# Setup of the constant tiles ones_left and kcat row 96: block fills moved from Pool to the Vector engine, reviewed with the prologue around it

A Trainium2 kernel in raw Bass, reviewed for correctness before it was run.

## The reference

~~~python
import numpy as np
import jax
import jax.numpy as jnp
def _softmax(x, axis=-1):
    return jax.nn.softmax(x, axis=axis)
def _gelu(x):
    return jax.nn.gelu(x, approximate=True)
def _silu(x):
    return jax.nn.silu(x)
def _sigmoid(x):
    return jax.nn.sigmoid(x)
def _layernorm(x, axis=-1, eps=1e-05):
    m = jnp.mean(x, axis=axis, keepdims=True)
    v = jnp.var(x, axis=axis, keepdims=True)
    return (x - m) / jnp.sqrt(v + eps)
def _scatter_add(tgt, idx, src, axis=0):
    return tgt.at[idx].add(src)
def _segment_sum(src, seg, n):
    return jax.ops.segment_sum(src, seg, n)
kernel_name = 'mk_flamingo_gated_d1_seqx_r2_7b05c7'
def setup_inputs(seed: int=0):
    np.random.seed(seed)
    _w = jnp.asarray
    def _rec_inputs():
        import jax
        import jax.numpy as jnp
        _rk = jax.random.key(seed)
        x = 7.22e-05 + 1 * jax.random.normal(jax.random.fold_in(_rk, 1), (4, 2048, 512), jnp.float32)
        _lenS = 2048 - jax.random.randint(jax.random.fold_in(_rk, 7), (4,), 0, max(1, 2048 // 4) + 1, jnp.int32)
        _lenS2 = 154 - jax.random.randint(jax.random.fold_in(_rk, 8), (4,), 0, max(1, 154 // 4) + 1, jnp.int32)
        _ctx_1024P = jax.random.normal(jax.random.fold_in(_rk, 11), (4, 16, 512), jnp.float32)
        _ctx_1024c = jax.random.dirichlet(jax.random.fold_in(_rk, 511), 0.3 * jnp.ones((16,), jnp.float32), (4, 154))
        _ctx_1024t = jnp.einsum('bsk,bkd->bsd', _ctx_1024c, _ctx_1024P)
        _ctx_1024t = _ctx_1024t * jax.lax.rsqrt(jnp.mean(jnp.square(_ctx_1024t)) + 1e-12) * 0.953939
        ctx_1024 = 4.14335e-05 + 0.999786 * (_ctx_1024t + 0.3 * jax.random.normal(jax.random.fold_in(_rk, 611), (4, 154, 512), jnp.float32))
        _g = jax.random.normal(jax.random.fold_in(_rk, 9001), (2, 1), jnp.float32)
        _g = jnp.sign(_g) * jnp.maximum(jnp.abs(_g), 1.0) + (_g == 0) * 1.0
        g_xattn = _g[0]
        g_ffn = _g[1]
        return (x, ctx_1024, g_xattn, g_ffn)
    x, ctx_1024, g_xattn, g_ffn = _rec_inputs()
    def _L0_xattn_setup():
        import jax, jax.numpy as jnp
        import numpy as np
        N_EMBD = 512
        N_HEAD = 16
        key = jax.random.key(seed)
        ks = jax.random.split(key, 8)
        C = N_EMBD
        s = 1.0 / np.sqrt(C)
        return {'x': jax.random.normal(ks[0], (8, 512, C), jnp.float32), 'encoder_output': jax.random.normal(ks[1], (8, 288, C), jnp.float32), 'Wq': jax.random.normal(ks[2], (C, C), jnp.float32) * s, 'bq': jnp.zeros((C,), jnp.float32), 'Wkv': jax.random.normal(ks[3], (2 * C, C), jnp.float32) * s, 'bkv': jnp.zeros((2 * C,), jnp.float32), 'Wo': jax.random.normal(ks[4], (C, C), jnp.float32) * s, 'bo': jnp.zeros((C,), jnp.float32)}
    _L0_xattn_all = _L0_xattn_setup()
    _L0_xattn_in = {k: v for k, v in _L0_xattn_all.items() if k in ('Wq', 'bq', 'Wkv', 'bkv', 'Wo', 'bo')}
    del _L0_xattn_all
    def _L0_ffn_setup():
        import jax, jax.numpy as jnp
        import numpy as np
        EXP_W, MAN_W = (4, 3)
        EXP_MAC, MAN_MAC = (5, 10)
        B, S, D = (8, 1024, 512)
        H = 4 * D
        def float_quantize(x, exp, man):
            bias = 2 ** (exp - 1) - 1
            min_exp = 1 - bias
            max_val = (2.0 - 2.0 ** (-man)) * 2.0 ** bias
            ax = jnp.abs(x)
            e = jnp.floor(jnp.log2(jnp.where(ax > 0, ax, 1.0)))
            e = jnp.maximum(e, float(min_exp))
            scale = jnp.exp2(e - man)
            q = jnp.round(x / scale) * scale
            q = jnp.where(jnp.abs(q) > max_val, jnp.sign(x) * jnp.inf, q)
            return jnp.where(ax == 0, x, q)
        key = jax.random.key(seed)
        k = jax.random.split(key, 5)
        return {'x': jax.random.normal(k[0], (B, S, D), dtype=jnp.float32), 'w1': jax.random.normal(k[1], (H, D), dtype=jnp.float32) * 0.02, 'b1': jax.random.normal(k[2], (H,), dtype=jnp.float32) * 0.02, 'w2': jax.random.normal(k[3], (D, H), dtype=jnp.float32) * 0.02, 'b2': jax.random.normal(k[4], (D,), dtype=jnp.float32) * 0.02}
    _L0_ffn_all = _L0_ffn_setup()
    _L0_ffn_in = {k: v for k, v in _L0_ffn_all.items() if k in ('w1', 'b1', 'w2', 'b2')}
    del _L0_ffn_all
    return {'x': x, 'ctx_1024': ctx_1024, 'g_xattn': g_xattn, 'g_ffn': g_ffn, 'L0_xattn_Wq': _L0_xattn_in['Wq'], 'L0_xattn_bq': _L0_xattn_in['bq'], 'L0_xattn_Wkv': _L0_xattn_in['Wkv'], 'L0_xattn_bkv': _L0_xattn_in['bkv'], 'L0_xattn_Wo': _L0_xattn_in['Wo'], 'L0_xattn_bo': _L0_xattn_in['bo'], 'L0_ffn_w1': _L0_ffn_in['w1'], 'L0_ffn_b1': _L0_ffn_in['b1'], 'L0_ffn_w2': _L0_ffn_in['w2'], 'L0_ffn_b2': _L0_ffn_in['b2']}
def reference(x, ctx_1024, g_xattn, g_ffn, L0_xattn_Wq, L0_xattn_bq, L0_xattn_Wkv, L0_xattn_bkv, L0_xattn_Wo, L0_xattn_bo, L0_ffn_w1, L0_ffn_b1, L0_ffn_w2, L0_ffn_b2):
    import jax
    import jax.numpy as jnp
    def _L0_xattn_ref(x, encoder_output, Wq, bq, Wkv, bkv, Wo, bo):
        import jax, jax.numpy as jnp
        import numpy as np
        N_EMBD = 512
        N_HEAD = 16
        B, T, C = x.shape
        I = encoder_output.shape[1]
        H, D = (N_HEAD, C // N_HEAD)
        q = jnp.einsum('btc,oc->bto', x, Wq) + bq
        kv = jnp.einsum('bic,oc->bio', encoder_output, Wkv) + bkv
        k, v = (kv[..., :C], kv[..., C:])
        q = q.reshape(B, T, H, D).transpose(0, 2, 1, 3)
        k = k.reshape(B, I, H, D).transpose(0, 2, 1, 3)
        v = v.reshape(B, I, H, D).transpose(0, 2, 1, 3)
        att = jnp.einsum('bhtd,bhid->bhti', q, k) * (1.0 / np.sqrt(D))
        att = jax.nn.softmax(att, axis=-1)
        y = jnp.einsum('bhti,bhid->bhtd', att, v)
        y = y.transpose(0, 2, 1, 3).reshape(B, T, C)
        return jnp.einsum('btc,oc->bto', y, Wo) + bo
    def _L0_ffn_ref(x, w1, b1, w2, b2):
        import jax, jax.numpy as jnp
        import numpy as np
        EXP_W, MAN_W = (4, 3)
        EXP_MAC, MAN_MAC = (5, 10)
        B, S, D = (8, 1024, 512)
        H = 4 * D
        def float_quantize(x, exp, man):
            bias = 2 ** (exp - 1) - 1
            min_exp = 1 - bias
            max_val = (2.0 - 2.0 ** (-man)) * 2.0 ** bias
            ax = jnp.abs(x)
            e = jnp.floor(jnp.log2(jnp.where(ax > 0, ax, 1.0)))
            e = jnp.maximum(e, float(min_exp))
            scale = jnp.exp2(e - man)
            q = jnp.round(x / scale) * scale
            q = jnp.where(jnp.abs(q) > max_val, jnp.sign(x) * jnp.inf, q)
            return jnp.where(ax == 0, x, q)
        h = jax.nn.relu(jnp.einsum('bsd,hd->bsh', x, w1) + b1)
        hq = float_quantize(h, EXP_W, MAN_W)
        wq = float_quantize(w2, EXP_W, MAN_W)
        bq = float_quantize(b2, EXP_MAC, MAN_MAC)
        out = jnp.einsum('bsh,dh->bsd', hq, wq) + bq
        out = float_quantize(out, EXP_MAC, MAN_MAC)
        return out
    x = x + jnp.tanh(g_xattn[0]) * _L0_xattn_ref(_layernorm(x, axis=-1), ctx_1024, L0_xattn_Wq, L0_xattn_bq, L0_xattn_Wkv, L0_xattn_bkv, L0_xattn_Wo, L0_xattn_bo)
    x = x + jnp.tanh(g_ffn[0]) * _L0_ffn_ref(_layernorm(x, axis=-1), L0_ffn_w1, L0_ffn_b1, L0_ffn_w2, L0_ffn_b2)
    return x
_drawn_inputs = setup_inputs
def setup_inputs(seed=0):
    import zlib
    import numpy as np
    out = dict(_drawn_inputs(seed))
    spreads = {'L0_xattn_bq': (0.0, 0.498), 'L0_xattn_bkv': (0.0, 0.1), 'L0_xattn_bo': (0.0, 0.1)}
    factors = {'L0_ffn_b1': 4.458, 'L0_ffn_b2': 3.458}
    for name, (base, spread) in spreads.items():
        noise = np.random.default_rng([zlib.crc32(name.encode()), seed]).standard_normal(out[name].shape)
        drawn = base * np.exp(spread * noise) if base else spread * noise
        out[name] = jnp.asarray(drawn.astype(out[name].dtype))
    for name, factor in factors.items():
        out[name] = (out[name] * factor).astype(out[name].dtype)
    return out
~~~

## The kernel before

This version failed with a data race:

~~~text
RaceCondition: Serialization hazard (Pool instruction with Q7 core 0 writing SBUF partitions 32-47 then Pool instruction with Q7 core 2 writing SBUF partitions 32-47): the earlier instruction is Pool instruction #11 and engine Pool is only synchronized with Pool instructions through #9 when the current instruction issues; two Q7 cores both reading, or both writing, the same 16 SBUF partitions at the same time can corrupt data and hang the Pool engine (seen on trn2 hardware). Make the Pool engine wait for the earlier instruction's completion before it issues the current one.
Earlier instruction:
I-18508 :  PL Memset out=[dt.float16@ones_left_set+4128:[[128, 26], [1, 32]]] mode=Const constant=15360 
Current instruction:
I-18513 :  PL TensorScalarPtr wait:S[ln1_stats]>=1 out=[dt.float32@rs1_set:[[8, 128], [1, 1]]] in=[dt.float32@mv1_set+1:[[8, 128], [1, 1]], 0.00001, 0.0000152587890625] op0=AluOpType.add reverse0=False op1=AluOpType.mult reverse1=False apply_transpose=False is_tensor_scalar_addr=False is_scalar_tensor_tensor=False is_tensor_tensor_scan=False negate_second_output=False  update:S[ln1_var]++1
~~~

Parts that the change does not touch are left out, as marked.

~~~python
from contextlib import ExitStack
import concourse.bass as bass
from concourse import mybir
F32 = mybir.dt.float32
F16 = mybir.dt.float16
F8 = mybir.dt.float8e4
U32 = mybir.dt.uint32
ALU = mybir.AluOpType
ACT = mybir.ActivationFunctionType
AX = mybir.AxisListType
ABSMAX = bass.bass_isa.ReduceOp.absmax
P = 128
C = 512
KT = C // P
NH, DH = 16, 32
GH = P // DH
HID = 2048
HT = HID // P
TILES = 4
CHUNK = TILES * P
DMA = 16
STACK = 3
PASSES = ((0, 0), (0, 1), (1, 0))
XS = 256.0
LN_EPS = 1e-5
TINY = 1e-30
PROB_LOG = 4.1588830833596715
SHIFT = 2.0 ** 14
Q_LOG, K_LOG = 10, 12
PERIOD = 28
XLOAD_AT = [-40, -38, -36, -34]
LN1_STAT_AT = [-33, -30, -27, -24]
LN1_APPLY_AT = [-32, -29, -26, -23]
XSPLIT_AT = [-31, -28, -25, -22]
XTURN_AT = [-30, -27, -24, -21]
Q_AT = [-12, -10, -8, -6]
STACK_AT = [-8, -2]
MAX_AT = [-10, -9, -8, -7, -6, -5, -4, -3, 2, 3, 4, 5, 6, 7, 8, 9]
SHIFT_AT = [-3, 9]
KBLK_AT = [-18]
KST_AT = [-16, -2]
VBLK_AT = [1]
LEFT_AT = [0, 7, 14, 21]
MAIN_AT = [7 * m + 1 + h for m in range(KT) for h in range(GH)]
VALUE_AT = [7, 14, 21, 28]
SPLIT_Y_AT = [9, 16, 23, 30]
RELOAD_AT = [28, 29, 30, 31]
RESID_AT = [30, 31, 32, 33]
O_AT = [33, 34, 35, 36]
LN2_AT = [34, 35, 36, 37]
X2TURN_AT = [35, 36, 37, 38]
HIDDEN_AT = [41, 42, 43, 45, 47, 49, 51, 52, 53, 54, 55, 56, 57, 58, 59, 60]
FFN_AT = [65, 66, 67, 68]
STORE_AT = [66, 67, 68, 69]
FIRST, LAST = -10, 70
LATE_KV = {6: 1, 7: 2, 8: 3, 9: 4, 10: 5, 11: 6, 12: 8}
WO_AT = {"mag": 2, "scale": 3, "hi": 3, "lo": 4}
# ... lines 58 to 64 left out
def build(nc, x, ctx_t, g_xattn, g_ffn, wq_t, bq, wk_t, bk, wv_t, bv, wo_t, bo, w1_t, b1, w2_t, b2, out):
    NB, NK = ctx_t.shape[2], ctx_t.shape[3]
    NCH = x.shape[0] // CHUNK
    CPB = NCH // NB
    LEFT = NK - P
    KW = P + DH
    HALF = NB // 2 * NK
    HK = 2 * NK
    x_dram = x.rearrange("(n p) d -> n p d", p=P)
    out_dram = out.rearrange("(n p) d -> n p d", p=P)
    with ExitStack() as es:
        def sb(name, shape, dt):
            return es.enter_context(nc.sbuf_tensor(name, shape, dt))
        def sem(name):
            return es.enter_context(nc.semaphore(name))
# ... lines 80 to 82 left out
        wo = sb("wo", [P, 2, KT, C], F16)
        kst = sb("kst", [P, 2, KT, NB * NK], F16)
        kcat = sb("kcat", [P, NH, KW], F16)
        kblk = sb("kblk", [P, KT, GH * NK], F16)
        vmain = sb("vmain", [P, NB, 2, C], F16)
        vleft = sb("vleft", [P, 2, C], F16)
        vblk = sb("vblk", [P, 2, KT, P], F16)
        ones = sb("ones", [P, DH], F16)
        ones_left = sb("ones_left", [P, P], F16)
        qstack = sb("qstack", [P, NH, CHUNK], F16)
        qparts = sb("qparts", [P, 2, KT, CHUNK], F16)
# ... lines 94 to 137 left out
        WKV = 2 * KT * C
        CTX = KT * NB * NK
        wk = w1_flat[:, 0:WKV].rearrange("p (a k n) -> p a k n", a=2, k=KT)
        wv = w1_flat[:, WKV:2 * WKV].rearrange("p (a k n) -> p a k n", a=2, k=KT)
        ctx = w1_flat[:, 2 * WKV:2 * WKV + 2 * CTX].rearrange("p (a k n) -> p a k n", a=2, k=KT)
        ctx_left = w1_flat[:, 2 * WKV + 2 * CTX:2 * WKV + 2 * CTX + 2 * KT * NB * LEFT].rearrange(
            "p (a k n) -> p a k n", a=2, k=KT)
        ctx32 = qstack[:].rearrange("p h t -> p (h t)").bitcast(F32)[:, 0:CTX]
        kv_stage = yT[:].rearrange("p a k t -> p (a k t)").bitcast(F32)
        bv32 = xn2[:]
        def bank(name):
            return es.enter_context(nc.psum_tensor(name, [P, 512], F32))
        m_ps = es.enter_context(nc.psum_tensor("m_ps", [P, 2, 512], F32))
# ... lines 151 to 178 left out
        w2_in = [sem(f"w2_in{n}") for n in range(4)]
        zeroed, cleared = sem("zeroed"), sem("cleared")
        chain = sem("chain")
        mags, amaxed, scaled, gate_done = sem("mags"), sem("amaxed"), sem("scaled"), sem("gate_done")
# ... lines 183 to 186 left out
        KV_JOBS = ([("k", m, 0) for m in range(KT)] + [("left", 0, 0), ("v", 0, 0)]
                   + [("k", m, 1) for m in range(KT)] + [("v", b, 0) for b in range(1, NB)])
        EARLY = KT + 2
# ... lines 190 to 217 left out
        def kv_parts(n):
# ... lines 219 to 221 left out
            if kind == "v":
                return [vmain[:, m, a, :] for a in range(2)], P, C
            return [vleft[0:NB * LEFT, a, :] for a in range(2)], NB * LEFT, C
        block = es.enter_context(nc.Block())
        @block.sync
        def _(sp):
# ... lines 228 to 250 left out
            def q_stack(c, pair):
# ... lines 252 to 255 left out
                for g in range(GH):
                    for r in range(STACK):
                        sp.dma_start(qstack[DH * r:DH * r + DH, 8 * pair + g:8 * pair + 8:GH, :],
                                     qparts[DH * g:DH * g + DH, r // 2, 2 * pair:2 * pair + 2, :]
                                     ).then_inc(stack_in[pair], DMA)
            def shift_row(c, pair):
# ... lines 262 to 268 left out
            def keys_diagonal(b, k):
                if b:
                    sp.wait_ge(scored, b * CPB * 16)
                else:
                    sp.wait_ge(kv_lo, KT)
                    sp.wait_ge(cleared, 1)
                if b == 2:
                    sp.wait_ge(kv_lo, EARLY + KT)
                for h in range(GH):
                    sp.dma_start(kblk[DH * h:DH * h + DH, :, h * NK:(h + 1) * NK],
                                 kst[DH * h:DH * h + DH, 0, :, b * NK:(b + 1) * NK]).then_inc(kblk_in, DMA)
            def keys_stacked(b, pair):
                if b:
                    lifted_before(b * CPB, pair)
                for g in range(GH):
                    for r in range(STACK):
                        sp.dma_start(kcat[DH * r:DH * r + DH, 8 * pair + g:8 * pair + 8:GH, 0:NK],
                                     kst[DH * g:DH * g + DH, r % 2, 2 * pair:2 * pair + 2, b * NK:(b + 1) * NK]
                                     ).then_inc(kcat_in[pair], DMA)
            def values_diagonal(b, k):
# ... lines 289 to 292 left out
                for h in range(GH):
                    for a in range(2):
                        sp.dma_start(vblk[DH * h:DH * h + LEFT, a, :, DH * h:DH * h + DH],
                                     vleft[LEFT * b:LEFT * b + LEFT, a, :].rearrange("p (m h d) -> p m h d", m=KT, h=GH)[:, :, h, :]
                                     ).then_inc(vblk_in, DMA)
            def reload(c, t):
# ... lines 299 to 356 left out
        def _(pe):
# ... lines 358 to 378 left out
            def keys_values(n):
# ... lines 380 to 391 left out
                elif kind == "v":
                    product(dst[:], lambda a, k: ctx[:, a, k, m * NK:m * NK + P],
                            lambda b, k: wv[:, b, k, :], KT).then_inc(kv_done, 1)
                else:
                    product(dst[0:NB * LEFT, :],
                            lambda a, k: ctx_left[:, a, k, :],
                            lambda b, k: wv[:, b, k, :], KT).then_inc(kv_done, 1)
# ... lines 399 to 426 left out
            def lift_left(c, m):
                lift_ready(c, m, 0)
                dst = s_ps[unit(c, m, 0) % 2]
                for h in range(GH):
                    last = pe.matmul(dst[DH * h:DH * h + DH, :], kcat[0:97, GH * m + h, P:KW],
                                     qstack[0:97, GH * m + h, :], start=True, stop=True)
                last.then_inc(lifted, 1)
            def lift_main(c, k):
                m, h = divmod(k, GH)
                lift_ready(c, m, 1 + h)
                pe.matmul(s_ps[unit(c, m, 1 + h) % 2][:], kcat[0:97, GH * m + h, 0:P],
                          qstack[0:97, GH * m + h, :], start=True, stop=True).then_inc(lifted, 1)
            def value(c, m):
# ... lines 440 to 446 left out
                for part in range(2):
                    for h in range(GH):
                        pe.matmul(d_ps[DH * h:DH * h + DH, :], ones[:], pmain[:, h, part, :],
                                  start=(part == 0), stop=False)
                    for h in range(GH):
                        last = pe.matmul(d_ps[DH * h:DH * h + DH, :], ones_left[:, DH * h:DH * h + DH],
                                         pleft[:, g % 2, part, :], start=False, stop=(part == 1))
                last.then_inc(den_done, 1)
                if g:
                    pe.wait_ge(y_scaled, g)
                for p, (a, q) in enumerate(PASSES):
                    for h in range(GH):
                        head = GH * m + h
                        pe.matmul(y_ps[DH * h:DH * h + DH, :], vmain[:, b, a, DH * head:DH * head + DH],
                                  pmain[:, h, q, :], start=(p == 0), stop=False)
                    for h in range(GH):
                        last = pe.matmul(y_ps[DH * h:DH * h + DH, :], vblk[:, a, m, DH * h:DH * h + DH],
                                         pleft[:, g % 2, q, :], start=False, stop=(p == 2))
                last.then_inc(valued, 1)
# ... lines 466 to 557 left out
                    act.wait_ge(xt_in[t % 2], (c * 2 + t // 2) * 2 * DMA)
                nc.scalar.copy(x16[:, t % 2, 0, :], xin[:, t, :]).then_inc(x_hi_done, 1)
            def x2_hi(c, t):
                act.wait_ge(ln2_done, c * TILES + t + 1)
                if c * 2 + t // 2:
                    act.wait_ge(x2t_in[t % 2], (c * 2 + t // 2) * 2 * DMA)
                nc.scalar.copy(x2_16[:, t % 2, 0, :], xn2[:]).then_inc(x2_hi_done, 1)
            def query_hi(c, m):
                act.wait_ge(q_moved, c * KT + m + 1)
                if c:
                    act.wait_ge(scored, (c - 1) * 16 + 4 * m + 4)
                    act.wait_ge(stack_in[m // 2], c * GH * STACK * DMA)
                nc.scalar.copy(qparts[:, 0, m, :], q32[:]).then_inc(q_hi, 1)
            def y_hi(c, m):
                act.wait_ge(y_scaled, group(c, m) + 1)
                if c and m == 0:
                    act.wait_ge(o_done, c * TILES)
                if c == 0 and m == 0:
                    act.wait_ge(kv_lo, len(KV_JOBS))
                nc.scalar.copy(yT[:, 0, m, :], y32[:]).then_inc(y_hi_done, 1)
            for t in range(TILES):
                x_hi(0, t)
            act.wait_ge(scaled, 1)
            hi_of(stage["wq"], flat(wq[:, 0]), sc[:, 2:3], part_hi)
            query_hi(0, 0)
            act.wait_ge(scaled, 2)
            hi_of(ctx32, flat(ctx[:, 0]), sc[:, 0:1], part_hi)
            query_hi(0, 1)
            hi_of(stage["wk"], flat(wk[:, 0]), sc[:, 1:2], part_hi)
            query_hi(0, 2)
            hi_of(stage["wv"], flat(wv[:, 0]), sc[:, 1:2], part_hi)
            query_hi(0, 3)
            act.wait_ge(w_in["small"], 5 * DMA)
            nc.scalar.activation(sc[:, 8:10], gates[:], ACT.Tanh).then_inc(gate_done, 1)
            for n in range(EARLY):
                keys_values(n)
            for beat in range(FIRST, (NCH - 1) * PERIOD + LAST):
                run(exp_left, LEFT_AT, beat)
                run(exp_main, MAIN_AT, beat)
                run(y_hi, SPLIT_Y_AT, beat)
                run(x2_hi, LN2_AT, beat)
                once(keys_values, LATE_KV, beat)
                run(lambda c, m: query_hi(c, m) if c else None, Q_AT, beat)
                run(relu, HIDDEN_AT, beat)
                run(lambda c, t: x_hi(c, t) if c else None, XSPLIT_AT, beat)
                once(wo_hi, {0: WO_AT["hi"]}, beat)
                once(w1_hi_part, W1_HI, beat)
                once(w2_part, W2_PART, beat)
        @block.vector
        def _(dve):
            steps = [0]
            def link(ins):
                steps[0] += 1
                ins.then_inc(chain, 1)
                dve.wait_ge(chain, steps[0])
            def magnitude(col, src, done=None):
                nc.vector.tensor_reduce(mag[:, col:col + 1], src, AX.X, ALU.max, apply_absolute_value=True
                                        ).then_inc(done or mags, 1)
            def powers(dst, rdst, src):
                link(nc.vector.tensor_scalar(dst, src, TINY, None, ALU.max))
                link(nc.vector.tensor_scalar(dst.bitcast(U32), dst.bitcast(U32), 0x7F800000, None,
                                             ALU.bitwise_and))
                link(nc.vector.reciprocal(rdst, dst))
            def lo_of(src, hi, dst, scale, hi_sem, n, done):
                dve.wait_ge(hi_sem, n)
                nc.vector.scalar_tensor_tensor(dst, src, scale, hi, ALU.mult, ALU.subtract).then_inc(done, 1)
            def flat(ap):
                return ap.rearrange("p k n -> p (k n)")
            def q_scales():
                dve.wait_ge(amaxed, 1)
                nc.vector.tensor_copy(amax[:, 9:10], amax[:, 0:1])
                link(nc.vector.scalar_tensor_tensor(amax[:, 11:12], amax[:, 0:1], float(C), amax[:, 1:2],
                                                    ALU.mult, ALU.add))
                powers(pw[:, 9:12:2], rp[:, 9:12:2], amax[:, 9:12:2])
                nc.vector.tensor_scalar(sc[:, 2:3], rp[:, 9:10], 2.0 ** 7, None, ALU.mult)
                nc.vector.scalar_tensor_tensor(sc[:, 6:7], rp[:, 11:12], 2.0 ** (Q_LOG - 7) / XS, pw[:, 9:10],
                                               ALU.mult, ALU.mult)
                link(nc.vector.tensor_scalar(sc[:, 4:5], rp[:, 11:12], 2.0 ** Q_LOG, None, ALU.mult))
                nc.vector.tensor_scalar(bias_s[:, 0:4], bias_in[:, 0:4], sc[:, 4:5], None, ALU.mult
                                        ).then_inc(scaled, 1)
            def kv_scales():
                dve.wait_ge(amaxed, 2)
                nc.vector.tensor_copy(amax[:, 7:8], amax[:, 2:3])
                nc.vector.tensor_tensor(amax[:, 5:6], amax[:, 5:6], amax[:, 6:7], ALU.max)
                link(nc.vector.tensor_tensor(amax[:, 8:9], amax[:, 3:4], amax[:, 4:5], ALU.max))
                link(nc.vector.tensor_tensor(amax[:, 2:3], amax[:, 7:8], amax[:, 8:9], ALU.mult))
                link(nc.vector.scalar_tensor_tensor(amax[:, 10:11], amax[:, 2:3], float(C), amax[:, 5:6],
                                                    ALU.mult, ALU.add))
                powers(pw[:, 7:11], rp[:, 7:11], amax[:, 7:11])
                nc.vector.tensor_scalar(sc[:, 0:2], rp[:, 7:9], 2.0 ** 7, None, ALU.mult).then_inc(scaled, 1)
                link(nc.vector.scalar_tensor_tensor(sc[:, 13:14], rp[:, 10:11], 2.0 ** (K_LOG - 14), pw[:, 7:8],
                                                    ALU.mult, ALU.mult))
                link(nc.vector.tensor_tensor(sc[:, 5:6], sc[:, 13:14], pw[:, 8:9], ALU.mult))
                nc.vector.scalar_tensor_tensor(sc[:, 7:8], pw[:, 10:11], 2.0 ** (-Q_LOG - K_LOG) * DH ** -0.5,
                                               pw[:, 11:12], ALU.mult, ALU.mult)
                link(nc.vector.tensor_scalar(sc[:, 3:4], rp[:, 10:11], 2.0 ** K_LOG, None, ALU.mult))
            def keys_values(n):
                dve.wait_ge(kv_done, n + 1)
                if n >= 2:
                    dve.wait_ge(kv_lo, n - 1)
                kind, m, h = KV_JOBS[n]
                parts, rows, cols = kv_parts(n)
                src = ring_bank("kv", 0, n)[0:rows, 0:cols]
                if kind == "k":
                    nc.vector.tensor_scalar(kv32(n)[0:rows, 0:cols], src, sc[:, 5:6], bias_s[:, 4 + m:5 + m],
                                            ALU.mult, ALU.add).then_inc(kv_moved, 1)
                else:
                    nc.vector.scalar_tensor_tensor(kv32(n)[0:rows], src, sc[0:rows, 5:6], bv32[0:rows],
                                                   ALU.mult, ALU.add).then_inc(kv_moved, 1)
            def wo_mag(n):
                dve.wait_ge(w_in["wo"], DMA)
                magnitude(7, stage["wo"], mag1)
            def wo_scale(n):
                dve.wait_ge(amax1, 1)
                powers(pw[:, 0:1], rp[:, 0:1], amax[:, 0:1])
                nc.vector.tensor_scalar(sc[:, 10:11], rp[:, 0:1], 2.0 ** 7, None, ALU.mult).then_inc(scaled, 1)
                link(nc.vector.scalar_tensor_tensor(sc[:, 12:13], pw[:, 0:1], 2.0 ** (-7 - K_LOG), pw[:, 10:11],
                                                    ALU.mult, ALU.mult))
                link(nc.vector.tensor_tensor(sc[:, 11:12], sc[:, 12:13], sc[:, 8:9], ALU.mult))
            def wo_lo(n):
                lo_of(stage["wo"], flat(wo[:, 0]), flat(wo[:, 1]), sc[:, 10:11], part_hi, 5, wo_ready)
            def w1_mag(n):
                dve.wait_ge(w1_in[n], DMA)
                dve.wait_ge(amax1, n + 1)
                magnitude(7, w1_stage[n], mag1)
            def w1_scale(n):
                dve.wait_ge(amax1, n + 2)
                powers(pw[:, 0:1], rp[:, 0:1], amax[:, 0:1])
                nc.vector.tensor_scalar(wsc[:, n, 0:1], rp[:, 0:1], 2.0 ** 7, None, ALU.mult).then_inc(scale1, 1)
                link(nc.vector.tensor_scalar(wsc[:, n, 1:2], pw[:, 0:1], 2.0 ** -7 / XS, None, ALU.mult))
            def w1_lo_part(n):
                lo_of(w1_stage[n], flat(w1[:, n, 0]), flat(w1[:, n, 1]), wsc[:, n, 0:1], w1_hi, n + 1, w1_ready)
            def row_max(c, u):
                m, t = divmod(u, TILES)
                dve.wait_ge(scored, c * 16 + u + 1)
                heads = slice(m % 2 * GH, m % 2 * GH + GH)
                nc.vector.tensor_reduce(smax[:, heads, t].rearrange("p (a h) -> p a h", a=2), score_view,
                                        AX.X, ALU.max).then_inc(maxed, 1)
            def shift(c, pair):
                n = 2 * c + pair
                dve.wait_ge(maxed, c * 16 + 8 * pair + 8)
                nc.vector.tensor_scalar(neg16[:], smax[:].rearrange("p h t -> p (h t)"), -1.0 / SHIFT, None, ALU.mult
                                        ).then_inc(negated, 1)
                dve.wait_ge(negated, n + 1)
                if c:
                    dve.wait_ge(shift_in[pair], c * 4 * DMA)
                nc.vector.transpose(negT[:, pair, :], neg16[:]).then_inc(shifted, 1)
            def normalise(c, m):
                g = group(c, m)
                dve.wait_ge(den_done, g + 1)
                if g:
                    dve.wait_ge(y_lo_done, g)
                else:
                    dve.wait_ge(chain, steps[0])
                nc.vector.reciprocal(y32[:], d_ps[:]).then_inc(inverted, 1)
                dve.wait_ge(inverted, g + 1)
                dve.wait_ge(valued, g + 1)
                nc.vector.tensor_tensor(y32[:], y_ps[:], y32[:], ALU.mult).then_inc(y_scaled, 1)
            def finish(c, t):
                dve.wait_ge(ffn_done, c * TILES + t + 1)
                if c + t:
                    dve.wait_ge(out_ready, c * TILES + t)
                nc.vector.tensor_tensor(ffn16[:], ring_bank("f", c, t)[:], bq2[:], ALU.add).then_inc(ffn_moved, 1)
                dve.wait_ge(ffn_moved, c * TILES + t + 1)
                tile_ = resid[:, c % 2, t, :]
                nc.vector.scalar_tensor_tensor(tile_, ffn16[:], sc[:, 9:10], tile_, ALU.mult, ALU.add
                                               ).then_inc(out_ready, 1)
            def query_out(c, m):
                dve.wait_ge(q_done, c * KT + m + 1)
                if c + m:
                    dve.wait_ge(q_lo, c * KT + m)
                nc.vector.tensor_scalar(q32[:], ring_bank("q", c, m)[:], sc[:, 6:7], bias_s[:, m:m + 1],
                                        ALU.mult, ALU.add).then_inc(q_moved, 1)
            def statistics(src, n, mv, own, done, count):
                nc.vector.bn_stats(bns[:, n, :], src).then_inc(own, 1)
                dve.wait_ge(own, count)
                nc.vector.bn_aggr(mv, bns[:, n, :]).then_inc(done, 1)
            def ln1_stat(c, t):
                dve.wait_ge(x_in[t], (c + 1) * DMA)
                statistics(xin[:, t, :], 0, mv1[:, t, :], ln1_bn, ln1_stats, c * TILES + t + 1)
            def ln1_apply(c, t):
                dve.wait_ge(ln1_rs, c * TILES + t + 1)
                nc.vector.tensor_scalar(xin[:, t, :], xin[:, t, :], mv1[:, t, 0:1], rs1[:, t, 1:2],
                                        ALU.subtract, ALU.mult).then_inc(ln1_done, 1)
            def residual(c, t):
                dve.wait_ge(o_done, c * TILES + t + 1)
                dve.wait_ge(resid_ready, c * TILES + t + 1)
                tile_ = resid[:, c % 2, t, :]
                nc.vector.scalar_tensor_tensor(tile_, ring_bank("o", c, t)[:], sc[:, 11:12], tile_, ALU.mult, ALU.add
                                               ).then_inc(o_moved, 1)
                dve.wait_ge(o_moved, c * TILES + t + 1)
                statistics(tile_, 1, mv2[:, t, :], ln2_bn, ln2_stats, c * TILES + t + 1)
            def ln2_apply(c, t):
                dve.wait_ge(ln2_rs, c * TILES + t + 1)
                if c + t:
                    dve.wait_ge(x2_split, c * TILES + t)
                nc.vector.tensor_scalar(xn2[:], resid[:, c % 2, t, :], mv2[:, t, 0:1], rs2[:, t, 1:2],
                                        ALU.subtract, ALU.mult).then_inc(ln2_done, 1)
            nc.vector.memset(minus_half[:], -0.5)
            nc.vector.memset(prob_log[:], PROB_LOG)
            for t in range(TILES + 1):
                if t < TILES:
                    if t:
                        dve.wait_ge(ln1_stats, t)
                    ln1_stat(0, t)
                if t:
                    ln1_apply(0, t - 1)
            dve.wait_ge(w_in["bias"], 2 * DMA)
            magnitude(1, bias_in[:, 0:4])
            magnitude(5, bias_in[:, 4:8])
            dve.wait_ge(w_in["wq"], DMA)
            magnitude(0, stage["wq"])
            q_scales()
            dve.wait_ge(w_in["ctx"], DMA)
            magnitude(2, ctx32)
            lo_of(stage["wq"], flat(wq[:, 0]), flat(wq[:, 1]), sc[:, 2:3], part_hi, 1, part_lo)
            dve.wait_ge(w_in["wk"], DMA)
            magnitude(3, stage["wk"])
            dve.wait_ge(w_in["wv"], DMA)
            magnitude(4, stage["wv"])
            dve.wait_ge(w_in["bv"], DMA)
            magnitude(6, bv32)
            query_out(0, 0)
            kv_scales()
            query_out(0, 1)
            lo_of(ctx32, flat(ctx[:, 0]), flat(ctx[:, 1]), sc[:, 0:1], part_hi, 2, part_lo)
            query_out(0, 2)
            lo_of(stage["wk"], flat(wk[:, 0]), flat(wk[:, 1]), sc[:, 1:2], part_hi, 3, part_lo)
            query_out(0, 3)
            nc.vector.tensor_scalar(bias_s[:, 4:8], bias_in[:, 4:8], sc[:, 3:4], None, ALU.mult)
            link(nc.vector.tensor_scalar(bv32, bv32, sc[:, 3:4], None, ALU.mult))
            lo_of(stage["wv"], flat(wv[:, 0]), flat(wv[:, 1]), sc[:, 1:2], part_hi, 4, part_lo)
            for n in range(EARLY):
                keys_values(n)
            dve.wait_ge(gate_done, 1)
            nc.vector.tensor_scalar(gbo[:], gbo[:], sc[:, 8:9], None, ALU.mult)
            link(nc.vector.tensor_copy(bq2[:], y32[:]))
            for beat in range(FIRST, (NCH - 1) * PERIOD + LAST):
                run(row_max, MAX_AT, beat)
                run(shift, SHIFT_AT, beat)
                run(normalise, VALUE_AT, beat)
                run(ln2_apply, LN2_AT, beat)
                once(keys_values, LATE_KV, beat)
                run(lambda c, m: query_out(c, m) if c else None, Q_AT, beat)
                run(residual, O_AT, beat)
                run(finish, FFN_AT, beat)
                run(lambda c, t: ln1_stat(c, t) if c else None, LN1_STAT_AT, beat)
                run(lambda c, t: ln1_apply(c, t) if c else None, LN1_APPLY_AT, beat)
                once(wo_mag, {0: WO_AT["mag"]}, beat)
                once(wo_scale, {0: WO_AT["scale"]}, beat)
                once(wo_lo, {0: WO_AT["lo"]}, beat)
                once(w1_scale, W1_SCALE, beat)
                once(w1_lo_part, W1_LO, beat)
                once(w1_mag, W1_MAG, beat)
        @block.gpsimd
        def _(pool):
            def weight_max(n):
                pool.wait_ge(mag1, n + 1)
                nc.gpsimd.partition_all_reduce(amax[:, 0:1], mag[:, 7:8], P, ABSMAX).then_inc(amax1, 1)
            def keys_values(n):
                pool.wait_ge(kv_hi, n + 1)
                parts, rows, cols = kv_parts(n)
                nc.gpsimd.tensor_tensor(parts[1], kv32(n)[0:rows, 0:cols], parts[0], ALU.subtract).then_inc(kv_lo, 1)
            def probs(c, m, u, part):
                n = unit(c, m, u)
                pool.wait_ge(exped, n + 1)
                nc.gpsimd.tensor_tensor(part[:, 1, :], p32[:, n % 2, :], part[:, 0, :], ALU.subtract
                                        ).then_inc(prob_lo, 1)
            def probs_left(c, m):
                probs(c, m, 0, pleft[:, group(c, m) % 2])
            def probs_main(c, k):
                m, h = divmod(k, GH)
                probs(c, m, 1 + h, pmain[:, h])
            def query_lo(c, m):
                pool.wait_ge(q_hi, c * KT + m + 1)
                nc.gpsimd.tensor_tensor(qparts[:, 1, m, :], q32[:], qparts[:, 0, m, :], ALU.subtract
                                        ).then_inc(q_lo, 1)
            def y_lo(c, m):
                pool.wait_ge(y_hi_done, group(c, m) + 1)
                nc.gpsimd.tensor_tensor(yT[:, 1, m, :], y32[:], yT[:, 0, m, :], ALU.subtract).then_inc(y_lo_done, 1)
            def x_lo(c, t):
                pool.wait_ge(x_hi_done, c * TILES + t + 1)
                nc.gpsimd.tensor_tensor(x16[:, t % 2, 1, :], xin[:, t, :], x16[:, t % 2, 0, :], ALU.subtract
                                        ).then_inc(x_split, 1)
            def x2_lo(c, t):
                pool.wait_ge(x2_hi_done, c * TILES + t + 1)
                nc.gpsimd.tensor_tensor(x2_16[:, t % 2, 1, :], xn2[:], x2_16[:, t % 2, 0, :], ALU.subtract
                                        ).then_inc(x2_split, 1)
            def add_bias(c, t):
                pool.wait_ge(resid_in[t], (c + 1) * DMA)
                tile_ = resid[:, c % 2, t, :]
                nc.gpsimd.tensor_tensor(tile_, tile_, gbo[:], ALU.add).then_inc(resid_ready, 1)
            def inverse_deviation(mv, rs, own, done, count):
                nc.gpsimd.tensor_scalar(rs[:, 0:1], mv[:, 1:2], LN_EPS, XS ** -2, ALU.add, ALU.mult
                                        ).then_inc(own, 1)
                pool.wait_ge(own, count)
                nc.gpsimd.tensor_tensor(rs[:, 1:2], rs[:, 0:1], minus_half[:], ALU.pow).then_inc(done, 1)
            def ln1_inverse(c, t):
                pool.wait_ge(ln1_stats, c * TILES + t + 1)
                inverse_deviation(mv1[:, t, :], rs1[:, t, :], ln1_var, ln1_rs, c * TILES + t + 1)
            def ln2_inverse(c, t):
                pool.wait_ge(ln2_stats, c * TILES + t + 1)
                inverse_deviation(mv2[:, t, :], rs2[:, t, :], ln2_var, ln2_rs, c * TILES + t + 1)
            nc.gpsimd.memset(kblk[:].rearrange("p m n -> p (m n)").bitcast(F32), 0.0)
            nc.gpsimd.memset(kcat[:, :, P:KW], 0.0)
            nc.gpsimd.memset(vblk[:].rearrange("p a m n -> p (a m n)").bitcast(F32), 0.0)
            nc.gpsimd.memset(ones[:], 1.0)
            nc.gpsimd.memset(ones_left[:].bitcast(F32), 0.0).then_inc(zeroed, 1)
            pool.wait_ge(zeroed, 1)
            for h in range(GH):
                nc.gpsimd.memset(ones_left[DH * h:DH * h + LEFT, DH * h:DH * h + DH], 1.0)
            nc.gpsimd.memset(kcat[96:97, :, 0:NK], SHIFT).then_inc(cleared, 1)
            for t in range(TILES):
                ln1_inverse(0, t)
                if t:
                    x_lo(0, t - 1)
            x_lo(0, TILES - 1)
            pool.wait_ge(mags, 3)
            nc.gpsimd.partition_all_reduce(amax[:, 0:2], mag[:, 0:2], P, ABSMAX).then_inc(amaxed, 1)
            pool.wait_ge(mags, 7)
            nc.gpsimd.partition_all_reduce(amax[:, 2:7], mag[:, 2:7], P, ABSMAX).then_inc(amaxed, 1)
            pool.wait_ge(part_lo, 2)
            for a in range(2):
                nc.gpsimd.tensor_copy(ctx_left[:, a].rearrange("p k (b n) -> p k b n", b=NB),
                                      ctx[:, a].rearrange("p k (b n) -> p k b n", b=NB)[:, :, :, P:NK]
                                      ).then_inc(left_ready, 1)
            for m in range(KT):
                query_lo(0, m)
            for n in range(EARLY):
                keys_values(n)
            for beat in range(FIRST, (NCH - 1) * PERIOD + LAST):
                run(probs_left, LEFT_AT, beat)
                run(probs_main, MAIN_AT, beat)
                run(y_lo, SPLIT_Y_AT, beat)
                run(x2_lo, LN2_AT, beat)
                once(keys_values, LATE_KV, beat)
                run(ln2_inverse, O_AT, beat)
                run(lambda c, m: query_lo(c, m) if c else None, Q_AT, beat)
                run(add_bias, RESID_AT, beat)
                run(lambda c, t: x_lo(c, t) if c else None, XSPLIT_AT, beat)
                run(lambda c, t: ln1_inverse(c, t) if c else None, LN1_STAT_AT, beat)
                once(weight_max, {0: WO_AT["mag"]}, beat)
                once(lambda n: weight_max(n + 1), W1_MAG, beat)
def kernel(x, ctx_1024, g_xattn, g_ffn, L0_xattn_Wq, L0_xattn_bq, L0_xattn_Wkv, L0_xattn_bkv, L0_xattn_Wo,
           L0_xattn_bo, L0_ffn_w1, L0_ffn_b1, L0_ffn_w2, L0_ffn_b2):
    import concourse.bacc as bacc
    import numpy as np
    from concourse.bass_utils import run_bass_kernel_spmd
    def by_rows(w):
        w = np.asarray(w).T
        return np.ascontiguousarray(w.reshape(-1, P, w.shape[1]).transpose(1, 0, 2))
    def by_feature(b):
        return np.ascontiguousarray(np.asarray(b).reshape(-1, P).T)
    x = np.asarray(x)
    B, S, D = x.shape
    ctx = np.asarray(ctx_1024)
    nb, nk, _ = ctx.shape
    wkv, bkv = np.asarray(L0_xattn_Wkv), np.asarray(L0_xattn_bkv)
    w1 = by_rows(L0_ffn_w1)
    arrays = {
        "x": np.ascontiguousarray(x.reshape(B * S, D)),
        "ctx_t": by_rows(ctx.reshape(nb * nk, D)).reshape(P, KT, nb, nk),
        "g_xattn": np.asarray(g_xattn), "g_ffn": np.asarray(g_ffn),
        "wq_t": by_rows(L0_xattn_Wq), "bq": by_feature(L0_xattn_bq),
        "wk_t": by_rows(wkv[:C]), "bk": by_feature(bkv[:C]),
        "wv_t": by_rows(wkv[C:]), "bv": np.ascontiguousarray(bkv[C:]),
        "wo_t": by_rows(L0_xattn_Wo), "bo": np.asarray(L0_xattn_bo),
        "w1_t": np.ascontiguousarray(w1.reshape(P, KT, 4, 512).transpose(0, 2, 1, 3)),
        "b1": by_feature(L0_ffn_b1),
        "w2_t": by_rows(L0_ffn_w2), "b2": np.asarray(L0_ffn_b2),
    }
    for k in ("wq_t", "wk_t", "wv_t"):
        arrays[k] = arrays[k].reshape(P, KT * C)
    arrays["wo_t"] = arrays["wo_t"].reshape(P, KT * C)
    nc = bacc.Bacc("TRN2", target_bir_lowering=False, num_devices=1)
    args = {n: nc.dram_tensor("in_" + n, a.shape, mybir.dt.from_np(a.dtype), kind="ExternalInput").ap()
            for n, a in arrays.items()}
    out = nc.dram_tensor("out_x", (B * S, D), F32, kind="ExternalOutput").ap()
    build(nc, out=out, **args)
    r = run_bass_kernel_spmd(nc, [{"in_" + n: a for n, a in arrays.items()}], core_ids=[0])
    return r.results[0]["out_x"].reshape(B, S, D)
~~~

## The change

The change fills the four 26x32 blocks of ones in `ones_left` and the shift row `kcat[96:97, :, 0:NK]` on the Vector engine instead of Pool. Every Pool memset left in the setup then starts at partition 0 and uses the same core-to-partition mapping as the layer-norm work that follows. Vector waits for `zeroed`, which Pool raises after its last zero fill, and raises `cleared`, so the sync engine's existing wait still covers all the constants.

~~~diff
--- before.py
+++ after.py
@@ -754,8 +754,12 @@
                 nc.vector.tensor_scalar(xn2[:], resid[:, c % 2, t, :], mv2[:, t, 0:1], rs2[:, t, 1:2],
                                         ALU.subtract, ALU.mult).then_inc(ln2_done, 1)
             nc.vector.memset(minus_half[:], -0.5)
             nc.vector.memset(prob_log[:], PROB_LOG)
+            dve.wait_ge(zeroed, 1)
+            for h in range(GH):
+                nc.vector.memset(ones_left[DH * h:DH * h + LEFT, DH * h:DH * h + DH], 1.0)
+            nc.vector.memset(kcat[96:97, :, 0:NK], SHIFT).then_inc(cleared, 1)
             for t in range(TILES + 1):
                 if t < TILES:
                     if t:
                         dve.wait_ge(ln1_stats, t)
@@ -862,12 +866,8 @@
             nc.gpsimd.memset(kcat[:, :, P:KW], 0.0)
             nc.gpsimd.memset(vblk[:].rearrange("p a m n -> p (a m n)").bitcast(F32), 0.0)
             nc.gpsimd.memset(ones[:], 1.0)
             nc.gpsimd.memset(ones_left[:].bitcast(F32), 0.0).then_inc(zeroed, 1)
-            pool.wait_ge(zeroed, 1)
-            for h in range(GH):
-                nc.gpsimd.memset(ones_left[DH * h:DH * h + LEFT, DH * h:DH * h + DH], 1.0)
-            nc.gpsimd.memset(kcat[96:97, :, 0:NK], SHIFT).then_inc(cleared, 1)
             for t in range(TILES):
                 ln1_inverse(0, t)
                 if t:
                     x_lo(0, t - 1)
~~~

## The check

The check is the build for the chip, then a run in the instruction-level simulator with its race detector on. The run must end, and the outputs must be finite and agree with the reference within bounds. The ways it can end:

A. it passes
B. a data race: two accesses to the same memory (SBUF, PSUM or DRAM) that nothing orders, a PSUM bank conflict among them
C. a semaphore race: a wait that different increments can meet, or an increment or clear that is not ordered with a wait and can change what the wait sees
D. deadlock or hang: instructions wait on each other for ever, whether the build finds the cycle, the simulator stops, or the run times out
E. NaN or inf turns up in an output or on the way
F. wrong values: finite, but they differ from the reference by more than the check allows
G. a read of memory that was never written or still holds another tile's data, or an access out of bounds
H. the build refuses the kernel: no space, an operand or instruction that the hardware rules do not allow, or a check of the builder such as low-precision accumulation
I. the chip stops the program with an error

## The review, before the run

**Moved fills.** Pool fills `kblk`, `kcat[:, :, P:KW]`, `vblk`, `ones` and `ones_left`, and the last memset raises `zeroed`. Vector runs `dve.wait_ge(zeroed, 1)` before it writes. `kcat[96, :, 128:154]` is written by both engines, and this wait orders the two writes, because the Pool memset of `kcat` precedes the one that signals. Pool waits on nothing before `zeroed`, so the new wait cannot block.

**Readers.** SP waits `cleared` in `keys_diagonal(0)` before the kblk DMAs. TensorE is ordered through those DMAs and the later kcat and vblk ones. The chain is now Pool, Vector, SP, DMA, TensorE, one hop longer but complete. `zeroed` and `cleared` each get one increment for a wait of 1.

**Operands.** The fills start at partitions 0, 32, 64 and 96 with 26 rows, or one row at 96. 16384 is exact in fp16. A memset has no inputs, so Vector's two-input quadrant hang does not apply.

**The reported Pool hazard.** The memset at partition 32 ran on core 0, while a 128-partition instruction gives partitions 32-47 to core 2. Every remaining Pool operand shown starts at partition 0, the 104-row `vleft` case included. `partition_all_reduce` is less visible, but it spans all 128 partitions.

**Layer-norm prologue.** `bns` reuse is guarded by `dve.wait_ge(ln1_stats, t)`. The `rs` read-after-write on Pool is guarded by `own`. `minus_half` is ordered through `ln1_stats`. The old run stopped at the first `ln1_inverse`, so everything after that is untested and needs tracing.

**Maxima.** `mags` reaches 3 after columns 1, 5 and 0, and 7 after columns 2, 3, 4 and 6. Both all-reduces can issue, `amaxed` reaches 2, and `kv_scales` can finish.

**Query and context prologue: least trust.** In Vector's order:

1. `lo_of(stage["wq"], ...)` takes `part_lo` to 1.
2. `query_out(0, 0)` has no `q_lo` wait, since c + m is 0.
3. `kv_scales()` runs.
4. `query_out(0, 1)` executes `dve.wait_ge(q_lo, c * KT + m)`, which is `q_lo >= 1`.
5. `lo_of(ctx32, ..., part_hi, 2, part_lo)` takes `part_lo` to 2.

In Pool's order, after the second all-reduce:

1. `pool.wait_ge(part_lo, 2)`.
2. Two `ctx_left` copies.
3. `query_lo(0, 0)`, the first increment of `q_lo`.

Vector at step 4 needs Pool's step 3, which sits behind Pool's step 1. That wait needs Vector's step 5, which sits behind Vector's step 4. `q_lo` stays at 0 and `part_lo` stays at 1.

ScalarE does not break the cycle. It completes `query_hi(0, 0)` and the ctx high half, then stops in `query_hi(0, 1)` on `q_moved >= 2`. The wait on `q_lo` is a real need: `q32` is one buffer, and Pool still has to read it for the low half of query 0.

The only increments of `part_lo` in view are Vector's `lo_of` calls, and `q_lo` is raised only by Pool's `query_lo`. An omitted line could break the cycle only by raising one of them from another engine. That would contradict the use of `part_lo >= 2` as "ctx low half written". ScalarE and Vector interleave the queries with the weight splits, whereas Pool handles all four queries after the context copy.

**Other checks.** Vector's reads of its own writes to `bias_s` and `sc` are ordered by `link`, or by the `part_hi` round trip. The steady-state order of `ln2_apply`, `residual` and `ln2_inverse` is consistent. The numerics are unchanged, and execution should stop before any output. A race earlier in the prologue is the main alternative.

Chances: A 5%, B 5%, C 1%, D 84%, E 1%, F 2%, G 1%, H 1%, I 0%.

Forecast: D

## The result

The version deadlocked.

~~~text
DeadlockException: Deadlock detected!
simulate(): machine quiescent with 55 timeline(s) still parked — deadlock:
  core 0 I-12795: parked on SemWait { wait: SyncWait { sync_type: semaphore, id: 139, ant_name: Some("q_moved"), wait_mode: sem_ge_imm, wait_value: Some(2), wait_reg: None }, receive_overhead_ns: 8 }
  core 0 I-12796: parked on DeviceAcquire { device: Engine { engine: Activation, component: WAIT_STAGE }, role: OTHER, parts: DeviceParts { mask: 65535, mode: 0 } }
  core 0 I-12798: parked on DeviceAcquire { device: Engine { engine: Activation, component: WAIT_STAGE }, role: OTHER, parts: DeviceParts { mask: 65535, mode: 0 } }
  core 0 I-12799: parked on DeviceAcquire { device: Engine { engine: Activation, component: WAIT_STAGE }, role: OTHER, parts: DeviceParts { mask: 65535, mode: 0 } }
  core 0 I-12801: parked on DeviceAcquire { device: Engine { engine: Activation, component: WAIT_STAGE }, role: OTHER, parts: DeviceParts { mask: 65535, mode: 0 } }
  core 0 I-12803: parked on DeviceAcquire { device: Engine { engine: Activation, component: WAIT_STAGE }, role: OTHER, parts: DeviceParts { mask: 65535, mode: 0 } }
  core 0 I-12805: parked on DeviceAcquire { device: Engine { engine: Activation, component: WAIT_STAGE }, role: OTHER, parts: DeviceParts { mask: 65535, mode: 0 } }
  core 0 I-12807: parked on DeviceAcquire { device: Engine { engine: Activation, component: WAIT_STAGE }, role: OTHER, parts: DeviceParts { mask: 65535, mode: 0 } }
  core 0 I-12809: parked on DeviceAcquire { device: Engine { engine: Activation, component: WAIT_STAGE }, role: OTHER, parts: DeviceParts { mask: 65535, mode: 0 } }
  core 0 I-15820: parked on SemWait { wait: SyncWait { sync_type: semaphore, id: 141, ant_name: Some("q_lo"), wait_mode: sem_ge_imm, wait_value: Some(1), wait_reg: None }, receive_overhead_ns: 7 }
  core 0 I-15822: parked on DeviceAcquire { device: Engine { engine: DVE, component: WAIT_STAGE }, role: OTHER, parts: DeviceParts { mask: 65535, mode: 0 } }
  core 0 I-15824: parked on DeviceAcquire { device: Engine { engine: DVE, component: WAIT_STAGE }, role: OTHER, parts: DeviceParts { mask: 65535, mode: 0 } }
  core 0 I-1717: parked on DeviceAcquire { device: Engine { engine: PE, component: WAIT_STAGE }, role: OTHER, parts: DeviceParts { mask: 65535, mode: 0 } }
  core 0 I-1717: parked on SemWait { w
~~~

## The repair

A later version passed the same check. Against the failing version:

~~~diff
--- before.py
+++ after.py
@@ -870,24 +870,26 @@
             for t in range(TILES):
                 ln1_inverse(0, t)
                 if t:
                     x_lo(0, t - 1)
             x_lo(0, TILES - 1)
             pool.wait_ge(mags, 3)
             nc.gpsimd.partition_all_reduce(amax[:, 0:2], mag[:, 0:2], P, ABSMAX).then_inc(amaxed, 1)
             pool.wait_ge(mags, 7)
             nc.gpsimd.partition_all_reduce(amax[:, 2:7], mag[:, 2:7], P, ABSMAX).then_inc(amaxed, 1)
+            for m in range(2):
+                query_lo(0, m)
             pool.wait_ge(part_lo, 2)
             for a in range(2):
                 nc.gpsimd.tensor_copy(ctx_left[:, a].rearrange("p k (b n) -> p k b n", b=NB),
                                       ctx[:, a].rearrange("p k (b n) -> p k b n", b=NB)[:, :, :, P:NK]
                                       ).then_inc(left_ready, 1)
-            for m in range(KT):
+            for m in range(2, KT):
                 query_lo(0, m)
             for n in range(EARLY):
                 keys_values(n)
             for beat in range(FIRST, (NCH - 1) * PERIOD + LAST):
                 run(probs_left, LEFT_AT, beat)
                 run(probs_main, MAIN_AT, beat)
                 run(y_lo, SPLIT_Y_AT, beat)
                 run(x2_lo, LN2_AT, beat)
                 once(keys_values, LATE_KV, beat)
~~~

## Which parts matter

Each of these was run through the same check:

- only the part of the repair at lines 879 to 879 (from `pool.wait_ge(part_lo, 2)`) of the failing version: failed with a data race ("RaceCondition: Single-core race (core 0) / READ(q32) without proper synchronization with prior op WRITE(q32) which is DVE instruction #53, but this READ is only synchronized with DVE instructions through #52. / Prior Instruction I-15825 : DVE TensorScalarPtr wait:S[q_lo]>=2 out=[dt.float32@q32_set:[[512, 128], [1, 512]]] in=[dt.float32@ring0_set:[[512, 128], [1, 512]], dt.float32@sc_set+6:[[16, 128], [1, 1]], dt.float32@bias_s_set+2:[[8, 128], [1, 1]]] op0=AluOpType.mult reverse0=False op1=AluOpType.add reverse1=False apply_transpose=False is_tensor_scal")
- only the part of the repair at lines 884 to 884 (from `for m in range(KT):`) of the failing version: deadlocked, as before

## Why

**The fault.** Vector and Pool visit the query and context steps of the prologue in opposite orders, and each waits for something the other does later.

Vector, in code order after `q_scales()`:

1. `lo_of(stage["wq"], ...)` raises `part_lo` to 1.
2. `query_out(0, 0)` has no `q_lo` wait, because c + m is 0. It raises `q_moved` to 1.
3. `kv_scales()` runs.
4. `query_out(0, 1)` executes `dve.wait_ge(q_lo, c * KT + m)`, that is `q_lo >= 1`.
5. `lo_of(ctx32, ..., part_hi, 2, part_lo)` would raise `part_lo` to 2.

Pool, in code order after its second all-reduce:

1. `pool.wait_ge(part_lo, 2)`.
2. The two `ctx_left` copies.
3. `for m in range(KT): query_lo(0, m)`, whose first trip makes the first increment of `q_lo`.

Vector's step 4 needs Pool's step 3, which lies behind Pool's step 1. Pool's step 1 needs Vector's step 5, which lies behind Vector's step 4. The values freeze at `part_lo` = 1 and `q_lo` = 0.

The tool text agrees. The entry just ahead of the two that name DVE is parked on `q_lo` with `wait_value: Some(1)`, which matches Vector's step 4. The first entry, just ahead of those that name Activation, is parked on `q_moved` with `wait_value: Some(2)`. That is `query_hi(0, 1)`, a victim of the second query never leaving Vector.

**The repair.** Its first part puts `for m in range(2): query_lo(0, m)` ahead of `pool.wait_ge(part_lo, 2)`. `query_lo(0, 0)` needs only `q_hi >= 1`, which does not depend on the context's low half. It raises `q_lo` to 1, Vector passes step 4, and step 5 satisfies Pool's wait. This removes the cycle itself.

Its second part, `for m in range(2, KT)`, keeps each query's low half to one execution. The runs of the parts show that both are needed:

- Line 884 alone deadlocked as before. Pool still has no `query_lo` ahead of its `part_lo` wait.
- Line 879 alone ended the deadlock but raced on `q32`. The full loop then repeats `query_lo(0, 0)` and `query_lo(0, 1)`, whose `q_hi` waits are already met. The earlier write reads `bias_s_set+2`, so it is `query_out(0, 2)`. A repeated Pool read that passed `part_lo >= 2` is ordered only through `lo_of(ctx32, ...)`, the Vector instruction just before it. This fits "#52" against "#53".

**What has nothing to do with it.** The moved fills, `dve.wait_ge(zeroed, 1)` and `cleared` take no part in the cycle; the parked Vector instruction lies well past them. The opposed orders are also in the version before the change, which stopped earlier on the Pool hazard. That it would have deadlocked without that stop is not run.

**Not settled.** The printed message is cut before any Pool entry and inside a TensorE entry. Pool's parked place is therefore inferred from the code, with the repair and its partial runs in support. By the same trace, moving only `query_lo(0, 0)` forward, with `range(1, KT)` afterwards, should also break the cycle (not run).

## On a chip

Yes, it would hang there: each engine runs its own instruction stream, and neither semaphore can ever reach its awaited value. The Trainium skill's "Debugging Trainium Hangs" gives unsatisfiable semaphore waits as a kernel-level cause of hangs; no chip run is shown.

## The review in hindsight

The review was right in both letter and cause. The deciding step was to write out Vector's and Pool's prologues as two numbered lists and then place each wait against its increment: "Vector at step 4 needs Pool's step 3, which sits behind Pool's step 1. That wait needs Vector's step 5, which sits behind Vector's step 4." It also predicted the ScalarE stop on `q_moved >= 2` that the message prints.

It looked beyond the diff for a sound reason: the old run ended at the first `ln1_inverse`, so that run had exercised nothing later in Pool's stream.

It also checked whether the `q_lo` wait could be dispensed with and answered that "`q32` is one buffer". The partial run of the repair bears this out: a `q32` read that was not ordered with a later query's write was reported as a race.

## What to carry to other kernels

When a change clears an early failure, trace the code after the old stopping point even though the diff leaves it alone, because the failed run did not exercise it. For each pair of engines that signal both ways, list waits and increments in each engine's own order, and look for two waits that each stand ahead of the increment the other needs. When a repair moves a loop's first trips earlier, take them out of the original loop: a repeated trip finds its wait already met and can read a buffer while it is being rewritten.
